# A change to a kernel

A Trainium2 kernel in raw Bass. Each change is traced through the code before it is run; then its result is given, and at the end why.

## The kernel

This version passes the check below. Parts that the changes do not touch are left out, as marked.

~~~python
from contextlib import ExitStack
import concourse.bass as bass
from concourse import mybir
F32 = mybir.dt.float32
BF16 = mybir.dt.bfloat16
I32 = mybir.dt.int32
U32 = mybir.dt.uint32
ALU = mybir.AluOpType
ACT = mybir.ActivationFunctionType
AX = mybir.AxisListType.X
P = 128
BANK = 512
# ... lines 13 to 15 left out
def attention_moe_kernel(nc, x, ctx, Wq, bq, Wk, bk, Wv, bv, Wo, bo, gamma, beta,
                         Wg, W1, W2, W3, Ws1, Ws2, Ws3, out):
    B, S, D = x.shape
    SK = ctx.shape[1]
    HD = Wq.shape[1]
    DH = 64
    NH = HD // DH
    E, _, H = W1.shape
    HS = Ws1.shape[1]
    TOPK = 4
    EPS_LN, EPS_ATT = 1e-5, 1e-3
    T = B * S
    KC = D // P
    HP = HD // P
    HK = NH * SK
    CK = (HK + P - 1) // P
    HKP = CK * P
    BK = B * SK
    HB = BANK // SK
    SB = -(-NH // HB)
    TG = 4
    GT = TG * P
    NT = T // P
    NG = NT // TG
    CAP = 4 * T * TOPK // E
    REG = CAP + P
    DUMMY = E * REG
    TRASH = DUMMY + P
# ... lines 44 to 51 stand in the diff
    EARLY = 5
    assert YPAIRS == NT * GT and NG == 2 * B and KC == 2 and HS == 2 * P and H == P and SB == 3 and BLOCKS <= 2 * P and TG * D == E * E and P % E == 0 and E & (E - 1) == 0
    xt = x.rearrange("b s d -> (b s) d")
    ot = out.rearrange("b s d -> (b s) d")
    lists = nc.dram_tensor("expert_lists", [TRASH + P, ROW], F32, kind="Internal").ap()
    xn2T_d = nc.dram_tensor("xn2T_d", [NG, P, KC * GT], F32, kind="Internal").ap()
    x2_d = nc.dram_tensor("x2_d", [T, D], F32, kind="Internal").ap()
    base_d = nc.dram_tensor("base_d", [T, D], F32, kind="Internal").ap()
    y_d = nc.dram_tensor("y_d", [YROWS, D], F32, kind="Internal").ap()
    with ExitStack() as stack:
        def sb(name, shape, dt=F32, scope=stack):
            return scope.enter_context(nc.sbuf_tensor(name, shape, dt))
        def sem(name):
            return stack.enter_context(nc.semaphore(name))
        big = sb("big", [P, E * EW])
        ew = big[:, :].rearrange("p (e n) -> p e n", e=E)
# ... lines 68 to 71 left out
        VO = avo[:, :, KC * HK:AVO].rearrange("p b (c n) -> p b c n", c=CK)
# ... lines 73 to 77 left out
        before = sb("before", [P, P], BF16)
# ... lines 79 to 84 left out
        block_m = sb("block_m", [P, 2], I32)
        block_e = sb("block_e", [P, 2], I32)
# ... lines 87 to 96 left out
        filler = sb("filler", [P, ROW])
        dummy_rows = sb("dummy_rows", [P, ROW])
# ... lines 99 to 121 left out
        p0.close()
        xin = sb("xin", [P, TG, D])
        xn = sb("xn", [P, TG, D])
        sm = sb("sm", [P, 2, HKP])
        pT = sb("pT", [P, 2, CK, P])
        x2g = (xin[:, :, :], xn[:, :, :])
        xg = pT[:, :, 0:KC * TG, :].rearrange("p i (k c) n -> p i k (c n)", k=KC)
        sg = sm[:, 0, 0:KC * GT].rearrange("p (k n) -> p k n", k=KC)
        sh = sm[:, 1, 0:KC * GT].rearrange("p (k n) -> p k n", k=KC)
        count = sb("count", [P, E])
        fill_at = sb("fill_at", [P, E], I32)
        nblk_i = sb("nblk_i", [P, 2, E], I32)
        nblk = sb("nblk", [P, E])
        upto = sb("upto", [P, E, E])
        blocks_upto = sb("blocks_upto", [P, E])
        past = sb("past", [P, 2, E])
# ... lines 138 to 144 stand in the diff
        ssum = sb("ssum", [P, 2, NH], scope=p1)
        sinv = sb("sinv", [P, 2, NH], scope=p1)
        res = sb("res", [P, TG, D], scope=p1)
        scaled = sb("scaled", [P, TG, D], scope=p1)
        xres = sb("xres", [P, 2, TG, D], scope=p1)
        x2 = sb("x2", [P, 2, TG, D], scope=p1)
        rows = sb("rows", [P, 2, TG, ROW], scope=p1)
        xn2T = sb("xn2T", [P, KC, GT], scope=p1)
        st2 = sb("st2", [P, TG, 6], scope=p1)
        mv2 = sb("mv2", [P, TG, 2], scope=p1)
        nw2 = sb("nw2", [P, 4, TG], scope=p1)
        st3 = sb("st3", [P, TG, 6], scope=p1)
        mv3 = sb("mv3", [P, TG, 2], scope=p1)
        nw3 = sb("nw3", [P, 4, TG], scope=p1)
        nmr3 = sb("nmr3", [P, TG], scope=p1)
        logits = sb("logits", [P, TG, E], scope=p1)
# ... lines 161 to 163 left out
        lexp = sb("lexp", [P, TG, E], scope=p1)
        prob = sb("prob", [P, TG, E], scope=p1)
        top = sb("top", [P, TG, 8], scope=p1)
        topi = sb("topi", [P, TG, 8], U32, scope=p1)
        topf = sb("topf", [P, TG, TOPK], scope=p1)
        onehot = sb("onehot", [P, TG, TOPK, E], scope=p1)
        mask = sb("mask", [P, TG, E], BF16, scope=p1)
        gsum = sb("gsum", [P, E], scope=p1)
        pos = sb("pos", [P, TG, E], scope=p1)
        valid = sb("valid", [P, TG, E], scope=p1)
        base_e = sb("base_e", [P, TG, E], scope=p1)
        slot_e = sb("slot_e", [P, TG, E], scope=p1)
        pairs_e = sb("pairs_e", [P, TG, TOPK, E], scope=p1)
        picked = sb("picked", [P, TG, TOPK, E], scope=p1)
        slotf = sb("slotf", [P, TG, TOPK], scope=p1)
        slot = sb("slot", [P, 2, TG, TOPK], U32, scope=p1)
# ... lines 180 to 189 stand in the diff
        ysum = big[:, 0:2 * TOPK * TG * D].rearrange("p (i k t d) -> p i k t d", i=2, k=TOPK, t=TG)
        final = pT[:, :, 0:TG * D // P, :].rearrange("p i (t c) n -> p i t (c n)", t=TG)
        psum = stack.enter_context(nc.psum_tensor("psum", [P, 8 * BANK], F32))
        def bank(i, n=1):
            return psum[:, i * BANK:(i + n) * BANK]
        scores_ps, pt_ps, o_ps, m_ps = bank(0, 3), bank(3, 3), bank(6), bank(7)
        def head_scores(h0, h1):
            at = h0 // HB * BANK + h0 % HB * SK
            return scores_ps[:, at:at + (h1 - h0) * SK]
        s = {n: sem(n) for n in """consts_raw consts upto_raw upto_ready
            ld_ctx ld_bias ld_wq ld_wk ld_wv ld_wo ld_bc ld_small ld_xs weights ld_base zeroed filled dummy_filled
            p0_psum p0_act p0_dve bo_h_ready bq_ready voT_padded split_step sbias_moved
            ln1_stats ln1_aggr ln1_step ln1_ready ln1g_ready pad_ready
            xn_ready xt_psum xnT_sbuf scores_psum nmax_ready exped inverted probs_ready
            pt_psum pT_sbuf out_psum res_ready res_stats mv2_ready scaled_ready ln2_step xb_ready x2_ready
            x2_stats mv3_ready ln3_step nmr3_ready rows_ready xn2T_psum xn2T_sbuf xn2T_stored
# ... lines 206 to 210 left out
            xbT_psum xbT_sbuf eh_psum eg_ready eh_ready ehT_psum ehT_sbuf yrow_ready eo_psum eo_ready
# ... lines 212 to 217 left out
        ld_x = [sem(f"ld_xblk{i}") for i in range(NX)]
        scattered = [sem(f"scattered{i}") for i in range(NX)]
        ld_x2g = [sem(f"ld_x2g{p}") for p in range(2)]
        base_stored = [sem(f"base_stored{p}") for p in range(2)]
        ld_y = [[sem(f"ld_y{p}_{k}") for k in range(TOPK)] for p in range(2)]
        stored = [sem(f"stored{p}") for p in range(2)]
        def wait(eng, name, n):
            if not isinstance(n, int) or n > 0:
                eng.wait_ge(s[name] if isinstance(name, str) else name, n)
        def counter(eng, name, first, by):
            due = eng.alloc_register(f"due_{name}")
            eng.reg_mov(due, first)
            def wait_due(n):
                if isinstance(n, int):
                    wait(eng, name, n)
                else:
                    eng.wait_ge(s[name], due)
                    eng.reg_add(due, due, by)
# ... lines 236 to 238 left out
        def live(j, p):
            return not isinstance(j, int) or 0 <= 2 * j + p < NG
        def tile_ago(j, p, t, d):
            return (*ago(j, p, -((t - d) // TG)), (t - d) % TG)
        def num(j, p, t=None):
            return j * 2 + p if t is None else j * (2 * TG) + (p * TG + t)
        def wrap(n, size):
            return n % size
        def phase1(eng, step):
            for g in range(2):
                for t in range(TG):
                    step(0, g, t)
            with eng.Fori(1, NG // 2) as j:
                for p in range(2):
                    for t in range(TG):
                        step(j, p, t)
        def drain(step, first, last):
            for n in range(first, last + 1):
                step(NG // 2, n // TG, n % TG)
        def shared_rest(eng, step):
# ... lines 259 to 279 stand in the diff
        products = [("bias",)]
        products += [("ctx", b) for b in range(B)]
        products += [("k", j) for j in range(HP)]
        products += [("sbias",)]
        products += [("v", j) for j in range(HP)]
        products += [("wq", j) for j in range(HP)]
        products += [("a", d, 2 * j + i) for j in range(HP) for d in range(KC) for i in range(2)]
        for d in range(KC):
            products += [("vo", d, h) for h in range(NH)]
            products += [("voT", d, b, c) for b in range(B) for c in range(0, CK, 4)]
        number = {q: i for i, q in enumerate(products)}
        mover = {q: "dve" if i % 2 or q[0] == "sbias" else "act" for i, q in enumerate(products)}
        norm_at = ("vo", 1, 1)
        mover.update({("vo", 1, h): "act" for h in range(2, 8)})
        moved_by = {e: [q for q in products if mover[q] == e] for e in ("act", "dve")}
        def p0_moved(eng, *qs):
            for e in ("act", "dve"):
                last = max((moved_by[e].index(q) for q in qs if mover[q] == e), default=None)
                if last is not None:
                    eng.wait_ge(s["p0_" + e], last + 1)
        def p0_bank(q):
            return bank(number[q] % 8)
        def phase0_over(eng):
            eng.wait_ge(s["ln1_ready"], 1)
            eng.wait_ge(s["sbias_moved"], 16 * 3 * B)
            eng.wait_ge(s["p0_act"], len(moved_by["act"]))
            eng.wait_ge(s["p0_dve"], len(moved_by["dve"]))
        def phase1_over(eng):
            for p in range(2):
                eng.wait_ge(lists_ready[p], 16 * TG * TOPK * NG // 2)
                eng.wait_ge(x2_stored[p], 16 * NG // 2)
            eng.wait_ge(s["xn2T_stored"], 16 * NG)
            eng.wait_ge(s["weights_ready"], NG)
            eng.wait_ge(s["xnT_sbuf"], NT + 1)
        block = stack.enter_context(nc.Block())
        @block.sync
        def _(sp):
# ... lines 317 to 326 left out
            for g in range(NG):
                if g:
                    sp.wait_ge(s["ln1_stats"], g * TG)
                sp.dma_start(xs, xt[g * GT:(g + 1) * GT, :].rearrange("(t p) d -> p t d", p=P)
# ... lines 331 to 336 left out
            def load_x(j, p, t):
                sp.dma_start(xin[:, t, :], xt[bass.ds(wrap(num(j, p, t), NT) * P, P), :]).then_inc(ld_xin[t], 16)
# ... lines 339 to 341 left out
            def load_experts(e0, e1, name):
                for k in range(KC):
                    for i, w in enumerate((W1, W3)):
                        at = (2 * k + i) * H
                        sp.dma_start(ew[:, e0:e1, at:at + H], w[e0:e1, k * P:(k + 1) * P, :].rearrange("e p n -> p e n")
                                     ).then_inc(s[name], 16)
                sp.dma_start(ew[:, e0:e1, 2 * D:3 * D], W2[e0:e1].rearrange("e p n -> p e n")).then_inc(s[name], 16)
# ... lines 349 to 351 left out
            sp.dma_start(lists[DUMMY:DUMMY + P, :], dummy_rows[:, :]).then_inc(s["dummy_filled"], 16)
            phase0_over(sp)
            def step(j, p, t):
# ... lines 355 to 358 left out
                if live(j, p):
                    sp.dma_start(y_d[bass.ds(num(j, p, t) * GT, GT), :].rearrange("(p r) d -> p r d", p=P),
                                 zero[:, :].unsqueeze(1).to_broadcast([P, TG, D])).then_inc(s["zeroed"], 16)
                if t == 2 and live(j, p):
                    wait(sp, "x2_ready", num(*ago(j, p, 1)) * TG)
                    sp.dma_start(xres[:, p, :, :], xt[bass.ds(num(j, p) * GT, GT), :]
                                 .rearrange("(t p) d -> p t d", p=P)).then_inc(ld_xres[p], 16)
                if t == 3 and live(*ago(j, p, 1)):
                    jh, ph = ago(j, p, 1)
                    wait(sp, "x2_ready", (num(jh, ph) + 1) * TG)
                    sp.dma_start(x2_d[bass.ds(num(jh, ph) * GT, GT), :].rearrange("(t p) d -> p t d", p=P),
                                 x2[:, ph, :, :]).then_inc(x2_stored[ph], 16)
                if t == 1 and live(*ago(j, p, 2)):
                    jh, ph = ago(j, p, 2)
                    wait(sp, "xn2T_sbuf", (num(jh, ph) + 1) * 2)
                    sp.dma_start(xn2T_d[bass.ds(num(jh, ph), 1), :, :].rearrange("o p n -> (o p) n"),
# ... lines 375 to 378 left out
            with sp.Fori(1, NG // 2 - 1) as j:
# ... lines 380 to 382 left out
            for t in range(TG):
                step(NG // 2 - 1, 0, t)
            sp.wait_ge(s["scores_psum"], (NT - 2 * TG) * SB)
            sp.wait_ge(s["out_psum"], NT - 2 * TG)
            for t in range(TG):
                load_experts(EARLY + (MIDDLE - EARLY) * t // TG, EARLY + (MIDDLE - EARLY) * (t + 1) // TG, "weights")
                step(NG // 2 - 1, 1, t)
            def store_base(i, p):
                wait(sp, "z_added", (num(i, p) + 1) * 2)
                sp.dma_start(base_d[bass.ds(num(i, p) * GT, GT), :].rearrange("(t p) d -> p t d", p=P), x2g[p]
                             ).then_inc(base_stored[p], 16)
            def load_shared(i, p):
                g = num(i, p)
                wait(sp, "s_psum", (g - 1) * 2)
                sp.dma_start(xg[:, p, :, :], xn2T_d[bass.ds(g, 1), :, :].rearrange("o p (k n) -> (o p) k n", k=KC)
                             ).then_inc(ld_xg[p], 16)
                if not isinstance(i, int) or i:
                    store_base(i - 1, p)
                wait(sp, base_stored[p], i * 16)
                sp.dma_start(x2g[p], x2_d[bass.ds(g * GT, GT), :].rearrange("(t p) d -> p t d", p=P)
# ... lines 403 to 405 left out
            for t in range(TG):
                sp.wait_ge(ld_xin[t], 16 * (NG + 1))
            sp.wait_ge(s["xn_ready"], NT + 2)
            sp.wait_ge(s["xt_psum"], NT + 1)
            sp.wait_ge(s["res_ready"], NT)
            for p in range(2):
                sp.wait_ge(x2_stored[p], 16 * (NG // 2 - p))
            sp.wait_ge(s["xn2T_stored"], 16 * (NG - 1))
            for p in range(2):
                load_shared(0, p)
            sp.wait_ge(s["scores_psum"], NT * SB)
            load_experts(MIDDLE, E, "weights")
            drain(step, 2, 2 * TG - 1)
            load_shared(1, 0)
            load_shared(1, 1)
            sp.wait_ge(x2_stored[1], 16 * NG // 2)
            sp.wait_ge(s["xn2T_stored"], 16 * NG)
            shared_rest(sp, load_shared)
# ... lines 424 to 435 stand in the diff
                store_base(NG // 2 - 1, p)
            for p in range(2):
                sp.wait_ge(base_stored[p], 16 * NG // 2)
            with sp.Fori(1, NG + 1) as i:
                load_turn(i, rows_of(i))
                sp.dma_start(base[:, bass.ds((i - 1) * TG, TG), :], base_d[bass.ds((i - 1) * GT, GT), :]
                             .rearrange("(t p) d -> p t d", p=P)).then_inc(s["ld_base"], 16)
            with sp.Fori(NG + 1, TURNS) as i:
# ... lines 444 to 450 stand in the diff
                                 .rearrange("(t p) d -> p t d", p=P)).then_inc(ld_y[p][k], 16)
            def store_final(i, p):
                wait(sp, "ysum_step", (num(i, p) + 1) * (TOPK * TG))
                sp.dma_start(ot[bass.ds(num(i, p) * GT, GT), :].rearrange("(t p) d -> p t d", p=P), final[:, p, :, :]
                             ).then_inc(stored[p], 16)
            for p in range(2):
                load_y(0, p)
            with sp.Fori(1, NG // 2) as i:
                for p in range(2):
                    store_final(i - 1, p)
                    load_y(i, p)
            for p in range(2):
                store_final(NG // 2 - 1, p)
            for p in range(2):
                sp.wait_ge(stored[p], 16 * NG // 2)
        @block.gpsimd
        def _(pool):
            kw = dict(allow_small_or_imprecise_dtypes=True)
            raw = [pool.memset(ident[:, :], 0.0),
# ... lines 470 to 474 left out
                   pool.iota(iota_e[:, :], [[1, E]], base=0, channel_multiplier=0, **kw),
                   pool.iota(region[:, :], [[REG, E]], base=-TRASH, channel_multiplier=-1, **kw),
                   pool.iota(region0[:, :], [[REG, E]], base=0, channel_multiplier=0, **kw),
                   pool.iota(trash_p[:, :], [[0, 1]], base=TRASH, channel_multiplier=1, **kw),
                   pool.iota(block_m[:, :], [[P, 2]], base=0, channel_multiplier=1),
                   pool.iota(block_i[:, :], [[P, 2]], base=0, channel_multiplier=1, **kw),
                   pool.iota(pair[:, :, :], [[P, TG], [T, TOPK]], base=0, channel_multiplier=1, **kw),
# ... lines 482 to 485 left out
            for rows_sb, at in ((filler, YPAIRS), (dummy_rows, YPAIRS + E * P)):
                pool.iota(rows_sb[:, D:ROW].bitcast(I32), [[P, E]], base=at, channel_multiplier=1
                          ).then_inc(s["consts_raw"], 1)
            pool.affine_select(out=ident[:, :], in_=ident[:, :], compare_op=ALU.not_equal, fill=1.0, base=0,
                               pattern=[[-1, P]], channel_multiplier=1).then_inc(s["consts_raw"], 1)
            pool.affine_select(out=before[:, :], in_=before[:, :], compare_op=ALU.is_gt, fill=0.0, base=0,
# ... lines 492 to 502 left out
            pool.affine_select(out=upto[:, :, :], in_=upto[:, :, :], compare_op=ALU.is_ge, fill=0.0, base=0,
# ... lines 504 to 506 left out
            def step(j, p, t):
                if live(j, p):
                    wait(pool, "inverted", num(j, p, t) + 1)
                    e3 = sm[:, t % 2, 0:HK].rearrange("p (h k) -> p h k", h=NH)
                    pool.tensor_tensor(e3, e3, sinv[:, t % 2, :].unsqueeze(2).to_broadcast([P, NH, SK]), ALU.mult
# ... lines 512 to 518 left out
                if t >= 2 and live(*ago(j, p, 2)):
# ... lines 520 to 524 left out
                    for tt in ((0, 1) if t == 2 else (2, 3)):
                        for k in range(TOPK):
                            pool.indirect_dma_start(
                                out=lists, out_offset=bass.IndirectOffsetOnAxis(ap=slot[:, ph, tt, k:k + 1], axis=0),
                                in_=rows[:, ph, tt, :], in_offset=None).then_inc(lists_ready[ph], 16)
            phase1(pool, step)
            drain(step, 0, 2 * TG - 1)
            pool.wait_ge(s["fill_ready"], 1)
            fill_from = [pool.alloc_register(f"fill{k}") for k in range(E // 4)]
            for e in range(0, E, E // 4):
                pool.reg_load(fill_from, fill_at[0:1, e:e + E // 4])
                for r in fill_from:
                    at = pool.snap(r, min_val=0, max_val=DUMMY - P)
                    pool.dma_start(lists[bass.ds(at, P), :], filler[:, :]).then_inc(s["filled"], 16)
            pool.wait_ge(s["zeroed"], 16 * NT)
            outputs_due = counter(pool, "eo_ready", NX + 1, 1)
            def scatter_block(i, q):
                wait(pool, "yrow_ready", i * NX + (q + 1))
                outputs_due(i * NX + (q + 1))
                pool.indirect_dma_start(
                    out=y_d, out_offset=bass.IndirectOffsetOnAxis(ap=yrow[:, q:q + 1], axis=0),
# ... lines 546 to 552 stand in the diff
            if eng == "act":
                if bias is None:
                    return nc.scalar.activation(dst, src, ACT.Copy)
                return nc.scalar.activation(dst, src, ACT.Identity, bias=bias)
            if bias is None:
                return nc.vector.tensor_copy(dst, src)
            return nc.vector.tensor_scalar(dst, src, bias, None, ALU.add)
        def p0_move(e, q):
            src, kind = p0_bank(q), q[0]
            if kind == "bias":
                return p0_copy(e, biasT[:, :], src[:, 0:NB])
            if kind == "ctx":
                return p0_copy(e, ctxT[:, :, q[1] * SK:(q[1] + 1) * SK],
                               src[:, 0:KC * SK].rearrange("p (k n) -> p k n", k=KC))
            if kind == "wq":
                return p0_copy(e, wqT[:, q[1], :], src[:, 0:D])
# ... lines 569 to 578 left out
            if kind == "voT":
                _, d, b, c = q
# ... lines 581 to 585 left out
        def _(act):
# ... lines 587 to 615 left out
            def step(j, p, t):
# ... lines 617 to 631 left out
                if live(j, p):
# ... lines 633 to 635 left out
                    for h in range(NH):
                        if h % HB == 0:
                            wait(act, "nmax_ready", n * 2 + (1 if h < 2 * HB else 2))
                        last = nc.scalar.activation(sm[:, t % 2, h * SK:(h + 1) * SK], head_scores(h, h + 1), ACT.Exp,
                                                    bias=nmax[:, t % 2, h:h + 1], accum_out=ssum[:, t % 2, h:h + 1])
                        if h % HB == HB - 1 or h == NH - 1:
                            last.then_inc(s["exped"], 1)
# ... lines 643 to 668 left out
            phase1(act, step)
            drain(step, 0, 1)
            def shared_silu(i, p, c):
                g = num(i, p)
                wait(act, "s_gated", (g - 1) * 2 + (c + 1))
                wait(act, "s_psum", g * 2 + (c + 1))
                nc.scalar.activation(sg[:, c, :], bank(c), ACT.Silu).then_inc(s["s_silu"], 1)
            def shared_step(i, p):
                for c in range(KC):
                    shared_silu(i, p, c)
            act.wait_ge(s["pt_psum"], NT * 3)
            shared_step(0, 0)
            drain(step, 2, TG)
            shared_step(0, 1)
            drain(step, TG + 1, 2 * TG - 1)
            shared_step(1, 0)
# ... lines 685 to 700 stand in the diff
            nc.vector.tensor_scalar(w[:, 0, :], var, eps, None, ALU.add).then_inc(s[name], 1)
            after(1)
            nc.vector.tensor_scalar(w[:, 1, :].bitcast(I32), w[:, 0, :].bitcast(I32), 1, None, ALU.logical_shift_right
                                    ).then_inc(s[name], 1)
            after(2)
            nc.vector.tensor_scalar(w[:, 2, :].bitcast(I32), w[:, 1, :].bitcast(I32), -1.0, float(RSQRT_SEED),
                                    ALU.mult, ALU.add).then_inc(s[name], 1)
            for k in range(NEWTON):
                after(3 + 3 * k)
                nc.vector.tensor_tensor(w[:, 3, :], w[:, 2, :], w[:, 2, :], ALU.mult).then_inc(s[name], 1)
                after(4 + 3 * k)
                nc.vector.scalar_tensor_tensor(w[:, 1, :], w[:, 3, :], -0.5, w[:, 0, :], ALU.mult, ALU.mult
                                               ).then_inc(s[name], 1)
                after(5 + 3 * k)
                nc.vector.scalar_tensor_tensor(w[:, 2, :], w[:, 1, :], 1.5, w[:, 2, :], ALU.add, ALU.mult
                                               ).then_inc(s[name], 1)
        @block.vector
        def _(dve):
# ... lines 719 to 740 left out
            for q in products:
                if q[0] == "ctx" and q[1] == B - 1:
# ... lines 743 to 748 left out
                    nc.vector.tensor_scalar(bo_h[:, :], biasT[:, 3 * HP:NB], 1.0 / NH, None, ALU.mult
# ... lines 750 to 762 left out
                if q == norm_at:
# ... lines 764 to 768 left out
                    nc.vector.scalar_tensor_tensor(ln1[:, :, 1], mv1[:, :, 0], -1.0, nw1[:, 2, :], ALU.mult, ALU.mult
                                                   ).then_inc(s["ln1_ready"], 1)
            def group_ln1(j, p):
                wait(dve, "xn_ready", (num(j, p) - 1) * TG)
                nc.vector.tensor_scalar(ln1g[:, p, :, :], ln1[:, bass.ds(wrap(num(j, p), NG) * TG, TG), :], 1.0, None, ALU.mult
# ... lines 774 to 782 left out
            def second_norm(jh, ph):
# ... lines 784 to 787 left out
                for t in range(TG):
                    wait(dve, "mv2_ready", g * TG + (t + 1))
                    wait(dve, "x2_ready", (g - 1) * TG + (t + 1))
                    nc.vector.scalar_tensor_tensor(scaled[:, t, :], res[:, t, :], mv2[:, t, 0:1], gamma_b[:, :],
                                                   ALU.subtract, ALU.mult).then_inc(s["scaled_ready"], 1)
                rsqrt(dve, "ln2_step", g * RSQRT_OPS, mv2[:, :, 1], EPS_ATT, nw2)
            def third_norm(jh, ph):
# ... lines 795 to 797 left out
                for t in range(TG):
# ... lines 799 to 801 left out
                    nc.vector.scalar_tensor_tensor(x2[:, ph, t, :], scaled[:, t, :], nw2[:, 2, t:t + 1],
                                                   xres[:, ph, t, :], ALU.mult, ALU.add).then_inc(s["x2_ready"], 1)
# ... lines 804 to 813 left out
                nc.vector.scalar_tensor_tensor(nmr3[:, :], mv3[:, :, 0], -1.0, nw3[:, 2, :], ALU.mult, ALU.mult
# ... lines 815 to 824 left out
            def choose(jh, ph):
# ... lines 826 to 831 left out
                nc.vector.tensor_tensor(prob[:, :, :], lexp[:, :, :], over_e(linv[:, :]), ALU.mult
# ... lines 833 to 854 left out
                nc.vector.tensor_tensor(pairs_e[:, :, :, :].rearrange("p t k e -> p (t k) e"),
                                        onehot[:, :, :, :].rearrange("p t k e -> p (t k) e"),
                                        pair[:, :, :].rearrange("p t k -> p (t k)").unsqueeze(2)
                                        .to_broadcast([P, TG * TOPK, E]), ALU.mult).then_inc(s["pairs_e_ready"], 1)
# ... lines 859 to 863 left out
                nc.vector.tensor_scalar(pair[:, :, :], pair[:, :, :], float(GT), None, ALU.add).then_inc(s["pair_ready"], 1)
                wait(dve, lists_ready[ph], jh * (16 * TG * TOPK))
                with nc.allow_low_precision(reason="whole numbers, sums of one of them and zeros"):
                    nc.vector.tensor_reduce(rows[:, ph, :, D:ROW].bitcast(I32),
                                            pairs_e[:, :, :, :].rearrange("p t k e -> p t e k"), AX, ALU.add
                                            ).then_inc(s["rows_of_y_ready"], 1)
                nc.vector.tensor_scalar(wtop[:, bass.ds(g * TG, TG), :], top[:, :, 0:TOPK], 1.0, None, ALU.mult
                                        ).then_inc(s["weights_ready"], 1)
            def place(jh, ph):
# ... lines 873 to 880 left out
                nc.vector.tensor_tensor(slot_e[:, :, :], base_e[:, :, :], valid[:, :, :], ALU.mult
                                        ).then_inc(s["slot_e_ready"], 1)
                wait(dve, "slot_e_ready", g + 1)
                nc.vector.tensor_tensor(picked[:, :, :, :], onehot[:, :, :, :],
                                        slot_e[:, :, :].unsqueeze(2).to_broadcast([P, TG, TOPK, E]), ALU.mult
# ... lines 886 to 931 left out
            def shared_gate(i, p):
                g = num(i, p)
                for c in range(KC):
                    wait(dve, "z_psum", g * 2)
                    wait(dve, "s_silu", g * 2 + (c + 1))
                    nc.vector.tensor_tensor(sh[:, c, :], sg[:, c, :], bank(2 + c), ALU.mult).then_inc(s["s_gated"], 1)
            def add_shared(i, p):
                wait(dve, ld_x2g[p], i * 16 + 16)
                for half in range(2):
                    wait(dve, "z_psum", num(i, p) * 2 + (half + 1))
                    x2_half = x2g[p][:, 2 * half:2 * half + 2, :].rearrange("p t d -> p (t d)")
                    nc.vector.tensor_tensor(x2_half, x2_half, bank(4 + half), ALU.add).then_inc(s["z_added"], 1)
# ... lines 944 to 958 left out
            tab_op(nc.vector.memset(tab[:, :], 0))
# ... lines 960 to 967 left out
            tab_op(nc.vector.tensor_tensor(nupto[:, :, :], upto[:, :, :],
                                           nblk[:, :].unsqueeze(1).to_broadcast([P, E, E]), ALU.mult))
# ... lines 970 to 972 left out
            tab_op(nc.vector.tensor_tensor(pastn[:, :, :], past[:, :, :],
                                           nblk[:, :].unsqueeze(1).to_broadcast([P, 2, E]), ALU.mult))
            expert, first, at, row, row1, past_end, turn_e, turned = (tabw[:, i, :] for i in range(8))
            tab_op(nc.vector.tensor_reduce(expert, past[:, :, :], AX, ALU.add))
            tab_op(nc.vector.tensor_reduce(first, pastn[:, :, :], AX, ALU.add))
            tab_op(nc.vector.tensor_tensor(at, block_i[:, :], first, ALU.subtract))
            tab_op(nc.vector.tensor_scalar(row, expert, float(REG), None, ALU.mult))
            tab_op(nc.vector.scalar_tensor_tensor(row1, at, float(P), row, ALU.mult, ALU.add))
            tab_op(nc.vector.tensor_scalar(tabf[:, :, 0], row1, float(DUMMY), None, ALU.min))
            tab_op(nc.vector.tensor_scalar(tabf[:, :, 1], expert, float(E - 1), None, ALU.min))
            tab_op(nc.vector.tensor_scalar(past_end, expert, float(E), None, ALU.is_ge))
            tab_op(nc.vector.tensor_scalar(block_e[:, :], block_m[:, :], E - 1, None, ALU.bitwise_and))
            tab_op(nc.vector.tensor_copy(turn_e, block_e[:, :]))
            tab_op(nc.vector.tensor_tensor(turned, past_end, turn_e, ALU.mult))
            tab_op(nc.vector.scalar_tensor_tensor(tabf[:, :, 2], tabf[:, :, 1], float(D), turned, ALU.add, ALU.subtract))
            shared_step(1, 0)
            dve.wait_ge(s["tab_psum"], 1)
            nc.vector.tensor_copy(tab[:, LAG:LAG + BLOCKS], o_ps[0:3, 0:BLOCKS]).then_inc(s["tab_ready"], 1)
            shared_step(1, 1)
# ... lines 992 to 1018 stand in the diff
                    wait(dve, ld_y[p][k], i * 16 + 16)
                    for t in range(TG):
                        if k:
                            wait(dve, "ysum_step", g * (TOPK * TG) + ((k - 1) * TG + t + 1))
                        if k == TOPK - 1:
                            wait(dve, stored[p], i * 16)
                        out_sb = ysum[:, p, k, t, :] if k < TOPK - 1 else final[:, p, t, :]
                        nc.vector.scalar_tensor_tensor(out_sb, ysum[:, p, k, t, :], wtop[:, bass.ds(g * TG + t, 1), k],
                                                       ysum[:, p, k - 1, t, :] if k else base[:, bass.ds(g * TG + t, 1), :], ALU.mult, ALU.add
                                                       ).then_inc(s["ysum_step"], 1)
            dve.wait_ge(s["ld_base"], 16 * NG)
            for p in range(2):
                sum_group(0, p)
            with dve.Fori(1, NG // 2) as i:
                for p in range(2):
                    sum_group(i, p)
        @block.tensor
        def _(pe):
            mm = nc.tensor.matmul
            def transpose(out, in_):
                n = in_.shape[0]
                return nc.tensor.transpose(out, in_, ident[0:n, 0:n])
            def product(q):
# ... lines 1042 to 1045 left out
                if kind == "ctx":
                    pe.wait_ge(s["ld_ctx"], 16)
                    for k in range(KC):
                        last = transpose(ps[:, k * SK:(k + 1) * SK], ctx_sb[:, q[1], k * P:(k + 1) * P])
                    return last
                if kind == "wq":
                    pe.wait_ge(s["ld_wq"], 16)
                    for k in range(KC):
                        last = transpose(ps[:, k * P:(k + 1) * P], wq_sb[:, k, q[1] * P:(q[1] + 1) * P])
                    return last
                if kind in "kv":
# ... lines 1057 to 1059 left out
                    for k in range(KC):
                        last = mm(ps[:, 0:BK], w_sb[:, k, q[1] * P:(q[1] + 1) * P], ctxT[:, k, :], start=k == 0,
                                  stop=k == KC - 1)
                    return last
                if kind == "sbias":
                    pe.wait_ge(s["bq_ready"], 3)
                    for j in range(HP):
                        p0_moved(pe, ("k", j))
                        last = mm(ps[0:NH, 0:BK], bq_heads[:, j, :], kT[:, j, :], start=j == 0, stop=j == HP - 1)
                    return last
                if kind == "a":
                    _, d, h = q
                    half = slice(h % 2 * DH, (h % 2 + 1) * DH)
                    p0_moved(pe, ("wq", h // 2), ("k", h // 2))
                    return mm(ps[:, 0:BK], wqT[half, h // 2, d * P:(d + 1) * P], kT[half, h // 2, :], start=True,
                              stop=True)
                if kind == "vo":
                    _, d, h = q
# ... lines 1078 to 1080 left out
                    return mm(ps[:, 0:BK], wo_sb[half, h // 2, d * P:(d + 1) * P], vT[half, h // 2, :], start=True,
                              stop=True)
                _, d, b, c = q
                pe.wait_ge(s["voT_padded"], 1)
                p0_moved(pe, *[("vo", d, h) for h in range(NH)])
                for i in range(min(4, CK - c)):
                    last = transpose(ps[:, i * P:(i + 1) * P], voT[:, b, (c + i) * P:(c + i + 1) * P])
                return last
# ... lines 1089 to 1096 left out
            def transpose_x(j, p, t):
                wait(pe, "xn_ready", num(j, p, t) + 1)
                for k in range(KC):
                    last = transpose(pt_ps[:, HKP + k * P:HKP + (k + 1) * P], xn[:, t, k * P:(k + 1) * P])
                return last
# ... lines 1102 to 1104 left out
            def step(j, p, t):
                n = num(j, p, t)
                b = batch(j, p)
                if live(j, p):
                    wait(pe, "xnT_sbuf", n + 1)
                    for c in range(SB):
# ... lines 1111 to 1113 left out
                        for k in range(KC):
                            mm(head_scores(h0, h1), xnT[:, t % 2, k, :], A[:, k, bass.ds(b, 1), cols], start=k == 0,
                               stop=False)
                        mm(head_scores(h0, h1), ones3[:, :], bias3[:, bass.ds(b, 1), cols], start=False, stop=True
# ... lines 1118 to 1120 left out
                def transpose_rows(jr, pr, half):
                    for tt in range(2):
                        for k in range(KC):
                            last = transpose(m_ps[:, (k * 2 + tt) * P:(k * 2 + tt + 1) * P],
                                             rows[:, pr, half * 2 + tt, k * P:(k + 1) * P])
                    last.then_inc(s["xn2T_psum"], 1)
                if t == 1 and live(j2, p2):
# ... lines 1128 to 1130 left out
                    for tt in range(TG):
                        counts = m_ps[:, tt * E:(tt + 1) * E]
                        mm(counts, before[:, :], mask[:, tt, :], start=True, stop=False)
                        for earlier in range(tt):
                            mm(counts, onesb[:, :], mask[:, earlier, :], start=False, stop=False)
                        last = mm(counts, onesb[:, :], before_sum[:, p2, :], start=False, stop=True)
                    last.then_inc(s["prefix_psum"], 1)
# ... lines 1138 to 1147 left out
                if live(jo, po):
                    m = num(jo, po, to)
                    wait(pe, "res_ready", m)
                    for c in range(CK):
                        if c % 4 == 0:
                            wait(pe, "pT_sbuf", m * 3 + (c // 4 + 1))
                        last = mm(o_ps[:, 0:D], pT[:, to % 2, c, :], VO[:, bass.ds(batch(jo, po), 1), c, :],
                                  start=c == 0, stop=c == CK - 1)
                    last.then_inc(s["out_psum"], 1)
# ... lines 1157 to 1160 left out
                if live(jm, pm):
                    m = num(jm, pm, tm)
                    wait(pe, "pT_sbuf", m * 3)
                    wait(pe, "xnT_sbuf", min(m + 3, NT + 1) if isinstance(m, int) else m + 3)
                    wait(pe, "probs_ready", m + 1)
                    for c in range(CK):
                        last = transpose(pt_ps[:, c * P:(c + 1) * P], sm[:, tm % 2, c * P:(c + 1) * P])
                        if c % 4 == 3 or c == CK - 1:
                            last.then_inc(s["pt_psum"], 1)
                if t == 3 and live(jh, ph):
                    wait(pe, "xn2T_sbuf", num(jh, ph) * 2 + 2)
                    for tt in range(TG):
                        for k in range(KC):
                            last = mm(m_ps[:, tt * E:(tt + 1) * E], xn2T[:, k, tt * P:(tt + 1) * P], wg[:, k, :],
                                      start=k == 0, stop=k == KC - 1)
                    last.then_inc(s["logits_psum"], 1)
# ... lines 1177 to 1181 left out
            def s_up(i, p, c):
                g = num(i, p)
                wait(pe, "s_gated", (g - 1) * 2 + (c + 1))
                for n in range(2):
                    for k in range(KC):
                        last = mm(bank(2 * n + c), ws13[:, k, n * HS + c * P:n * HS + (c + 1) * P], xg[:, p, k, :],
                                  start=k == 0, stop=k == KC - 1)
                last.then_inc(s["s_psum"], 1)
            def s_down(i, p):
                g = num(i, p)
                wait(pe, "s_gated", g * 2 + 2)
                for t in range(TG):
                    if t % 2 == 0:
                        wait(pe, "z_added", (g - 1) * 2 + (t // 2 + 1))
                    for c in range(KC):
                        last = mm(bank(4 + t // 2)[:, t % 2 * D:(t % 2 + 1) * D], sh[:, c, t * P:(t + 1) * P],
                                  ws2[:, c, :], start=c == 0, stop=c == KC - 1)
                    if t % 2:
                        last.then_inc(s["z_psum"], 1)
# ... lines 1201 to 1209 left out
            drain(step, 2, TG - 1)
            shared_step(0, 1)
            drain(step, TG, 2 * TG - 1)
            pe.wait_ge(s["earlier_ready"], NG)
            pe.wait_ge(s["pos_sbuf"], NG)
            mm(m_ps[:, 0:E], onesb[:, :], before_sum[:, NG % 2, :], start=True, stop=True).then_inc(s["count_psum"], 1)
            shared_step(1, 0)
            pe.wait_ge(s["res_ready"], NT)
            pe.wait_ge(s["tab_step"], TAB_OPS)
            for n in range(2):
                size = min(P, BLOCKS - n * P)
                last = transpose(o_ps[0:3, n * P:n * P + size], tabf[0:size, n, :])
            last.then_inc(s["tab_psum"], 1)
            shared_step(1, 1)
            shared_rest(pe, shared_step)
            shared_step(NG // 2, 0)
# ... lines 1226 to 1259 stand in the diff
def kernel(**inputs):
    import numpy as _np
    import concourse.bacc as _bacc
    from concourse import mybir as _mybir
    from concourse.bass_utils import run_bass_kernel_spmd as _run
    nc = _bacc.Bacc("TRN2", target_bir_lowering=False, num_devices=1)
    arrays, args = {}, []
    for name in _INS:
        a = _np.ascontiguousarray(inputs[name])
        arrays[f"in_{name}"] = a
        args.append(nc.dram_tensor(f"in_{name}", a.shape, _mybir.dt.from_np(a.dtype), kind="ExternalInput").ap())
    shape = inputs["x"].shape
    args.append(nc.dram_tensor("out_y", shape, _mybir.dt.float32, kind="ExternalOutput").ap())
    attention_moe_kernel(nc, *args)
    r = _run(nc, [arrays], core_ids=[0])
    return r.results[0]["out_y"]
~~~

## The check

Each version is built for the chip and then run in the instruction-level simulator with its race detector on. The run must end, and the outputs must be finite and agree with the reference within bounds. A version can fail by a data race, a semaphore race, a deadlock, NaN or inf, wrong values, a read of memory that it has not written, or a refusal by the build. The simulator fills memory that was never written with NaN and refuses most reads of bytes that still belong to an earlier tile. The race detector takes semaphore waits and drains, with what follows from them, as order. Queue order serves between TensorE's matmuls and transposes, except in the row-tile case below; on another engine it does not order a compute instruction's write after an earlier compute instruction's read, whatever the distance. It also counts as data races, when nothing orders them, two engines on one PSUM bank and 32-partition quadrant, reads included; two matmuls from different row tiles of one tiling mode into one bank and quadrant; and two Pool instructions in which different Q7 cores both read or both write the same 16 partitions, the cores being counted from each operand's start partition. A wait on an engine's compute instruction covers its earlier compute instructions. Most reads of SBUF or PSUM bytes last written under another tensor's name are refused, padding included.

## Change 1, to the kernel above

~~~diff
--- before.py
+++ after.py
@@ -44,8 +44,10 @@
     ROW = D + E
     NX = 8
     BLOCKS = -(-((T * TOPK + E * (P - 1)) // P) // NX) * NX
-    LAG = 3
-    TURNS = BLOCKS // NX
+    AT_UP, AT_HT, LAG = 2, 4, 6
+    NB4 = 4
+    NTURN = 16
+    TURNS = BLOCKS // NTURN
     YPAIRS = TOPK * T
     YROWS = YPAIRS + 2 * E * P
     EW = 3 * D
@@ -138,7 +140,7 @@
         pastn = sb("pastn", [P, 2, E])
         tabw = sb("tabw", [P, 8, 2])
         tabf = sb("tabf", [P, 2, 3])
-        tab = sb("tab", [3, LAG + BLOCKS + NX], I32)
+        tab = sb("tab", [3, LAG + BLOCKS + NTURN], I32)
         p1 = ExitStack()
         xnT = sb("xnT", [P, 2, KC, P], scope=p1)
         nmax = sb("nmax", [P, 2, NH], scope=p1)
@@ -180,10 +182,10 @@
         nupto = scaled[:, :, :].rearrange("p t d -> p (t d)").rearrange("p (e f) -> p e f", e=E)
         p1.close()
         xblk = sb("xblk", [P, NX, ROW])
-        xbT = sb("xbT", [P, 2, KC, P])
+        xbT = sb("xbT", [P, NB4, KC, P])
         eg = sb("eg", [P, 2, H])
-        eh = sb("eh", [P, 2, H])
-        ehT = sb("ehT", [P, 2, P])
+        eh = sb("eh", [P, NB4, H])
+        ehT = sb("ehT", [P, NB4, P])
         eo = sm[:, :, :].rearrange("p i n -> p (i n)")[:, 0:NX * D].rearrange("p (q d) -> p q d", q=NX)
         yrow = sb("yrow", [P, NX], U32)
         base = sb("base", [P, NT, D])
@@ -259,21 +261,22 @@
             with eng.Fori(2, NG // 2) as i:
                 for p in range(2):
                     step(i, p)
-        def turns(eng, stages, order, load_turn=None):
+        def turns(eng, stages, order, n, load_turn=None):
             def turn(i, qs, skip):
                 of_turn = load_turn(i) if load_turn else None
                 for q in qs:
                     for lag in order:
                         if not skip(q, lag):
-                            stages[lag](i + (q - lag) // NX, (q - lag) % NX, of_turn and of_turn(q, lag))
-            turn(0, range(NX), lambda q, lag: q < lag)
-            with eng.Fori(1, TURNS) as i:
-                turn(i, range(NX), lambda q, lag: False)
-            turn(TURNS, range(LAG), lambda q, lag: q >= lag)
+                            stages[lag]((i + (q - lag) // n) * n + (q - lag) % n, (q - lag) % n,
+                                        of_turn and of_turn(q, lag))
+            turn(0, range(n), lambda q, lag: q < lag)
+            with eng.Fori(1, BLOCKS // n) as i:
+                turn(i, range(n), lambda q, lag: False)
+            turn(BLOCKS // n, range(LAG), lambda q, lag: q >= lag)
         def table(eng, name, row, n, max_val):
             regs = [eng.alloc_register(f"{name}{k}") for k in range(n)]
             def load_turn(i):
-                eng.reg_load(regs, tab[row:row + 1, bass.ds(i * NX, n)])
+                eng.reg_load(regs, tab[row:row + 1, bass.ds(i * NTURN, n)])
                 values = [eng.snap(r, min_val=0, max_val=max_val) for r in regs]
                 return lambda q, lag: values[q - lag + LAG] if q - lag + LAG < n else None
             return load_turn
@@ -424,12 +427,12 @@
             sp.wait_ge(s["filled"], 16 * E)
             sp.wait_ge(s["dummy_filled"], 16)
             sp.wait_ge(s["tab_ready"], 1)
-            rows_of = table(sp, "first_row", 0, LAG + NX, DUMMY)
+            rows_of = table(sp, "first_row", 0, LAG + NTURN, DUMMY)
             def load_turn(i, of_turn):
-                for q in range(NX):
-                    wait(sp, "xbT_psum", (i - 1) * NX + (q + 1))
-                    wait(sp, "yrow_ready", (i - 1) * NX + (q + 1))
-                    sp.dma_start(xblk[:, q, :], lists[bass.ds(of_turn(q, 0), P), :]).then_inc(ld_x[q], 16)
+                for q in range(NTURN):
+                    wait(sp, "xbT_psum", i * NTURN + (q + 1 - NX))
+                    wait(sp, "yrow_ready", i * NTURN + (q + 1 - NX))
+                    sp.dma_start(xblk[:, q % NX, :], lists[bass.ds(of_turn(q, 0), P), :]).then_inc(ld_x[q % NX], 16)
             phase1_over(sp)
             load_turn(0, rows_of(0))
             for p in range(2):
@@ -444,7 +447,7 @@
                 load_turn(i, rows_of(i))
             sp.wait_ge(s["eo_psum"], BLOCKS)
             for q in range(NX):
-                sp.wait_ge(scattered[q], 16 * TURNS)
+                sp.wait_ge(scattered[q], 16 * BLOCKS // NX)
             def load_y(i, p):
                 for k in range(TOPK):
                     sp.dma_start(ysum[:, p, k, :, :], y_d[bass.ds(num(i, p) * GT + k * T, GT), :]
@@ -546,7 +549,7 @@
                     in_=eo[:, q, :], in_offset=None).then_inc(scattered[q], 16)
             for q in range(NX):
                 scatter_block(0, q)
-            with pool.Fori(1, TURNS) as i:
+            with pool.Fori(1, BLOCKS // NX) as i:
                 for q in range(NX):
                     scatter_block(i, q)
         def p0_copy(eng, dst, src, bias=None):
@@ -685,16 +688,15 @@
             shared_step(1, 1)
             shared_rest(act, shared_step)
             phase1_over(act)
-            def silu(i, q, _):
-                b = i * NX + q
+            def silu(b, q, _):
                 wait(act, "eh_ready", b - 1)
                 wait(act, "eh_psum", b + 1)
                 nc.scalar.activation(eg[:, q % 2, :], bank(2 + q % 2)[:, 0:H], ACT.Silu).then_inc(s["eg_ready"], 1)
-            def move_eo(i, q, _):
-                wait(act, scattered[q], i * 16)
-                wait(act, "eo_psum", i * NX + (q + 1))
+            def move_eo(b, q, _):
+                wait(act, scattered[q], (b - q) * (16 // NX))
+                wait(act, "eo_psum", b + 1)
                 nc.scalar.activation(eo[:, q, :], bank(6 + q % 2)[:, 0:D], ACT.Copy).then_inc(s["eo_ready"], 1)
-            turns(act, {1: silu, LAG: move_eo}, (1, LAG))
+            turns(act, {AT_UP: silu, LAG: move_eo}, (AT_UP, LAG), NX)
         def rsqrt(dve, name, base, var, eps, w):
             def after(i):
                 dve.wait_ge(s[name], base + i)
@@ -992,27 +994,25 @@
             shared_rest(dve, shared_step)
             shared_step(NG // 2, 0)
             phase1_over(dve)
-            def move_xbT(i, q, col):
-                b = i * NX + q
-                wait(dve, "eh_psum", b - 1)
-                wait(dve, scattered[q], i * 16)
+            def move_xbT(b, q, col):
+                x = q % NX
+                wait(dve, "eh_psum", b + (1 - NB4))
+                wait(dve, scattered[x], (b - x) * (16 // NX))
                 wait(dve, "xbT_psum", b + 1)
-                nc.vector.tensor_copy(xbT[:, q % 2, :, :].rearrange("p k n -> p (k n)"), bank(q % 2)[:, 0:D]
+                nc.vector.tensor_copy(xbT[:, q % NB4, :, :].rearrange("p k n -> p (k n)"), bank(q % 2)[:, 0:D]
                                       ).then_inc(s["xbT_sbuf"], 1)
-                nc.vector.tensor_copy(yrow[:, q:q + 1], xblk[:, q, bass.ds(col, 1)].bitcast(U32)
+                nc.vector.tensor_copy(yrow[:, x:x + 1], xblk[:, x, bass.ds(col, 1)].bitcast(U32)
                                       ).then_inc(s["yrow_ready"], 1)
-            def gate(i, q, _):
-                b = i * NX + q
-                wait(dve, "ehT_psum", b - 1)
+            def gate(b, q, _):
+                wait(dve, "ehT_psum", b + (1 - NB4))
                 wait(dve, "eg_ready", b + 1)
-                nc.vector.tensor_tensor(eh[:, q % 2, :], eg[:, q % 2, :], bank(2 + q % 2)[:, H:2 * H], ALU.mult
+                nc.vector.tensor_tensor(eh[:, q % NB4, :], eg[:, q % 2, :], bank(2 + q % 2)[:, H:2 * H], ALU.mult
                                         ).then_inc(s["eh_ready"], 1)
-            def move_ehT(i, q, _):
-                b = i * NX + q
-                wait(dve, "eo_psum", b - 1)
+            def move_ehT(b, q, _):
+                wait(dve, "eo_psum", b + (1 - NB4))
                 wait(dve, "ehT_psum", b + 1)
-                nc.vector.tensor_copy(ehT[:, q % 2, :], bank(4 + q % 2)[:, 0:P]).then_inc(s["ehT_sbuf"], 1)
-            turns(dve, {0: move_xbT, 1: gate, 2: move_ehT}, (0, 2, 1), table(dve, "y_col", 2, LAG + NX, ROW - 1))
+                nc.vector.tensor_copy(ehT[:, q % NB4, :], bank(4 + q % 2)[:, 0:P]).then_inc(s["ehT_sbuf"], 1)
+            turns(dve, {0: move_xbT, AT_UP: gate, AT_HT: move_ehT}, (0, AT_HT, AT_UP), NTURN, table(dve, "y_col", 2, LAG + NTURN, ROW - 1))
             def sum_group(i, p):
                 g = num(i, p)
                 for k in range(TOPK):
@@ -1226,34 +1226,31 @@
             pe.wait_ge(s["weights"], 16 * (2 * KC + 1) * (TG + 2))
             pe.wait_ge(s["tab_ready"], 1)
             pe.wait_ge(s["z_added"], 2 * NG)
-            def block_T(i, q, _):
-                b = i * NX + q
+            def block_T(b, q, _):
+                x = q % NX
                 wait(pe, "xbT_sbuf", b - 1)
-                wait(pe, ld_x[q], (i + 1) * 16)
+                wait(pe, ld_x[x], (b - x) * (16 // NX) + 16)
                 for k in range(KC):
-                    last = transpose(bank(q % 2)[:, k * P:(k + 1) * P], xblk[:, q, k * P:(k + 1) * P])
+                    last = transpose(bank(q % 2)[:, k * P:(k + 1) * P], xblk[:, x, k * P:(k + 1) * P])
                 last.then_inc(s["xbT_psum"], 1)
-            def block_up(i, q, e):
-                b = i * NX + q
+            def block_up(b, q, e):
                 wait(pe, "eh_ready", b - 1)
                 wait(pe, "xbT_sbuf", b + 1)
                 for k in range(KC):
-                    last = mm(bank(2 + q % 2)[:, 0:2 * H], xbT[:, q % 2, k, :],
+                    last = mm(bank(2 + q % 2)[:, 0:2 * H], xbT[:, q % NB4, k, :],
                               ew[:, bass.ds(e, 1), k * 2 * H:(k + 1) * 2 * H], start=k == 0, stop=k == KC - 1)
                 last.then_inc(s["eh_psum"], 1)
-            def block_hT(i, q, _):
-                b = i * NX + q
+            def block_hT(b, q, _):
                 wait(pe, "ehT_sbuf", b - 1)
                 wait(pe, "eh_ready", b + 1)
-                transpose(bank(4 + q % 2)[:, 0:P], eh[:, q % 2, :]).then_inc(s["ehT_psum"], 1)
-            def block_down(i, q, e):
-                b = i * NX + q
+                transpose(bank(4 + q % 2)[:, 0:P], eh[:, q % NB4, :]).then_inc(s["ehT_psum"], 1)
+            def block_down(b, q, e):
                 wait(pe, "eo_ready", b - 1)
                 wait(pe, "ehT_sbuf", b + 1)
-                mm(bank(6 + q % 2)[:, 0:D], ehT[:, q % 2, :], ew[:, bass.ds(e, 1), 2 * D:3 * D], start=True, stop=True
+                mm(bank(6 + q % 2)[:, 0:D], ehT[:, q % NB4, :], ew[:, bass.ds(e, 1), 2 * D:3 * D], start=True, stop=True
                    ).then_inc(s["eo_psum"], 1)
-            turns(pe, {0: block_T, 1: block_up, 2: block_hT, LAG: block_down}, (0, 1, 2, LAG),
-                  table(pe, "expert", 1, LAG + NX, E - 1))
+            turns(pe, {0: block_T, AT_UP: block_up, AT_HT: block_hT, LAG: block_down}, (0, AT_UP, AT_HT, LAG), NTURN,
+                  table(pe, "expert", 1, LAG + NTURN, E - 1))
 TAB_OPS = 21
 _INS = ["x", "ctx_1024"] + ["L0_xattn_" + n for n in ("Wq", "bq", "Wk", "bk", "Wv", "bv", "Wo", "bo", "gamma", "beta")] \
     + ["L0_ffn_" + n for n in ("Wg", "W1", "W2", "W3", "Ws1", "Ws2", "Ws3")]
~~~

### Trace

1. The hunks, in order.
- Constants: `AT_UP, AT_HT, LAG = 2, 4, 6`, `NB4 = 4`, `NTURN = 16`, `TURNS = BLOCKS // NTURN`.
- `tab` has `LAG + BLOCKS + NTURN` columns.
- `xbT`, `eh` and `ehT` go from 2 to 4 slots; `eg` stays at 2.
- `turns` takes a length `n` and hands each stage a block number `b`; `table` steps by `NTURN`.
- SP: 16 loads a turn into 8 `xblk` slots, and a final wait on `scattered`.
- Pool: the loop bound becomes `BLOCKS // NX`.
- ACT: `silu` and `move_eo` in turns of 8.
- DVE: `move_xbT`, `gate` and `move_ehT` in turns of 16.
- PE: `block_T`, `block_up`, `block_hT` and `block_down` in turns of 16, banks 0 to 7.

2. Does BLOCKS divide by 16? `KC == 2` gives D = 256, and `TG * D == E * E` gives E = 32. `NG == 2 * B` gives T = 1024·B. Then (4096·B + 32·127)//128 = 32B + 31, rounded up to a multiple of 8: 32(B+1). That divides by 16, so TURNS = 2B + 2. SP runs turn 0, then `Fori(1, NG + 1)` for turns 1 to 2B, then `Fori(NG + 1, TURNS)` for the single turn 2B + 1. All BLOCKS are loaded and the last loop is not empty. With B = 2: 96 blocks, 6 turns, NG = 4.

3. Index arithmetic in `turns`. The stage gets (i + (q−lag)//n)·n + (q−lag)%n = i·n + q − lag.
- Turn 0, n = 16, q = 5: lag 0 gives block 5, lag 2 gives 3, lag 4 gives 1, lag 6 is skipped.
- Turn 1, q = 0, lag 6: (1−1)·16 + 10 = 10, slot 10.
- Final turn, q = 0 to 5: lag 6 gives BLOCKS−6 to BLOCKS−1, lag 4 gives BLOCKS−4 to BLOCKS−1, lag 2 gives BLOCKS−2 and BLOCKS−1.

ACT with n = 8 covers the same blocks over BLOCKS/8 turns. Since 8 and 16 are even, `q % 2` is the block's parity on each engine, and `q % NB4` is b mod 4 on PE and DVE. ACT's `eo[:, q]` is b mod 8, which matches Pool's slot.

4. Table. Block i·16 + q − lag sits at column LAG + that block. `values[q - lag + LAG]` after a load from column i·16 is the same column. The largest index is 15 + 6 = 21 < 22. The last load starts at BLOCKS and ends at BLOCKS + 22, exactly the width of `tab`. Columns outside the copied part are zeroed by `memset(tab[:, :], 0)`, and the copy writes `LAG:LAG + BLOCKS`. No unwritten read. Each `reg_load` now fills 22 registers rather than 11 on SP, DVE and PE. The Trainium skill does not say how many an engine has, so this stays an open build risk.

5. SP loads. Block b waits `xbT_psum` ≥ b − 7 and `yrow_ready` ≥ b − 7. For block 8 both are 1: PE has transposed block 0 from slot 0, and DVE has copied its row column. Blocks 0 to 7 have n ≤ 0, skipped by `wait`. In turn 1, q = 3, block 19 needs 12, so block 11 is finished, the previous user of slot 3. PE then waits `ld_x[3]` ≥ (19−3)·2 + 16 = 48: blocks 3, 11 and 19. Only one load per semaphore is in flight, because PE had to pass the previous count before `xbT_psum` rose. That respects the skill page on DMA, where two flights on one semaphore can satisfy a wait early.

6. Can `load_turn(0)` hang, as it now waits for progress before SP reaches `store_base(NG // 2 - 1, p)`? PE needs `weights`, `tab_ready` and `z_added` at 2·NG. The last `z_added` needs `ld_x2g`, issued inside `shared_rest` before this point. The final `store_base` supplies none of those, nor do DVE, ACT or Pool need it for blocks. Pool's `zeroed` increments come from phase 1 and `filled` is Pool's own. Turn 0 can progress.

7. xbT and banks 0, 1. `block_T(b)` waits `xbT_sbuf` ≥ b − 1, so block b−2 has left the bank. `move_xbT(b)` waits `eh_psum` ≥ b − 3, so `block_up(b-4)`, the last reader of slot b%4, is complete. At b = 4 the count is 1. `yrow[x]` is rewritten after `scattered[x]` ≥ (b−x)·2; for b = 21, x = 5 that is 32: blocks 5 and 13 scattered. The next scatter on that semaphore follows this write's `yrow_ready`, so no other increment can meet the wait.

8. Banks 2, 3, `eg` and `eh`. `block_up(b)` waits `eh_ready` ≥ b − 1, so gate b−2 has read the bank, and that gate came after its `silu`. `silu(b)` waits the same count before reusing two-slot `eg`. Do ACT and DVE meet on a bank? `gate(b)` waits `eg_ready` ≥ b + 1, so `silu(b)` is over, and `silu(b+1)` uses the other bank. `silu(b+2)` waits for `block_up(b+2)`, itself after gate b. `gate(b)` waits `ehT_psum` ≥ b − 3, so `block_hT(b-4)` has read `eh[b%4]`. The PSUM page's bank × quadrant rule is met.

9. Banks 4 to 7, `ehT`, `eo`. `block_hT(b)` waits `ehT_sbuf` ≥ b − 1 for its bank and `eh_ready` ≥ b + 1 for data. `move_ehT(b)` waits `eo_psum` ≥ b − 3: `block_down(b-4)` is done with the slot. `block_down(b)` waits `eo_ready` ≥ b − 1. `move_eo(b)` waits `scattered[q]` at 16·(b//8); b = 17 gives (17−1)·2 = 32. Pool's loop makes 12 turns of 8 for B = 2, and `outputs_due` still starts at 9 and steps by 1.

10. Cycles, by slot s.
- PE needs DVE's `move_xbT(s-2)`, `gate(s-4)` and `move_ehT(s-6)`, all of DVE slot s−2, and ACT's `move_eo(s-8)` of slot s−2.
- DVE slot s needs PE slot s or earlier, `silu(s-2)` of ACT slot s, and the scatter of block s−8, whose output left in ACT slot s−2.
- ACT slot s needs PE slot s, DVE slot s−2 and older scatters.

Every edge goes to the same slot along PE → ACT → DVE or to an older slot. No loop closes. The same holds in the short final turn.

11. Space and reused bytes. The additions after `p1.close()` are 2048 + 1024 + 1024 bytes. Tensors there sum to 9216 + 4096 + 1024 + 2048 + 2048 + 32 + 8192·B, which is 34848 for B = 2. The named `p1` tensors `xres`, `x2`, `rows`, `res`, `scaled`, `xn2T`, `xnT` alone are 8192 + 8192 + 9216 + 4096 + 4096 + 4096 + 2048 = 39936. If B is 2 the peak stays in `p1`; B is not printed. `tab` adds 44 bytes outside. The shifted `eg`, `eh`, `ehT` and `base` cover other `p1` bytes. DVE's first write to `xbT` follows `xbT_psum` from PE, queued after PE's phase 1 work, and the `s_silu` waits cover ACT's. ACT's `eg` write follows `eh_psum`; SP's `base` follows `tab_ready` and `phase1_over`. DVE's `nupto` reads precede `tab_ready`. Each new buffer is written under its own name before its read.

12. End. `scattered[q]` at 16·BLOCKS//8 is one scatter per eight blocks, correct for all eight slots, and `eo_psum` ≥ BLOCKS precedes reuse of `big` by `ysum`. The block stages' operands keep their shapes, dtypes and partitions, so their legality is unchanged.

13. Weighing. No printed line yields a race, hang or wrong index. The riskiest new access is the write of `xbT[:, q % NB4]` while `block_up` trails by two slots; it is closed by `wait(dve, "eh_psum", b + (1 - NB4))`. What remains is a build refusal over the 22 table registers or space, neither shown by the code. The forecast is a pass.

Verdict before the run: it passes the check (chance of passing: 77 in 100).

### Result

The version passed the check. It also gave the right result on a Trainium2 chip.

## Why change 1 passed

A near version deadlocked:

~~~text
DeadlockException: Deadlock detected!
simulate(): machine quiescent with 5 timeline(s) still parked — deadlock:
  The program has branches, so an instruction said to be still to come may never run.
  Core 0: DVE is stuck at I-5104 (EventSemaphore, just before kernel.py:1026): ld_base (Sem114) is 0 and must be >= 128. Nothing found on this core adds to it.
  Core 0: ACT is stuck at I-8749 (EventSemaphore, just after kernel.py:698): barrier_Pool_Activation_PE_DVE_SP_release (Sem97) is 0 and must be >= 1. PL I-8758 (EventSemaphore) would add 4, but comes 1 instruction after I-8757, where PL is stuck.
[cut]
~~~

From that version to this one (the hunks that bear on the fault; 6 others are left out):

~~~diff
--- before.py
+++ after.py
@@ -433,9 +434,4 @@
                     wait(sp, "yrow_ready", i * NTURN + (q + 1 - NX))
                     sp.dma_start(xblk[:, q % NX, :], lists[bass.ds(of_turn(q, 0), P), :]).then_inc(ld_x[q % NX], 16)
-                    if q == 0 and (not isinstance(i, int) or i):
-                        for g in range(NG // (TURNS - 1)):
-                            sp.dma_start(base[:, bass.ds(((i - 1) * (NG // (TURNS - 1)) + g) * TG, TG), :],
-                                         base_d[bass.ds(((i - 1) * (NG // (TURNS - 1)) + g) * GT, GT), :]
-                                         .rearrange("(t p) d -> p t d", p=P)).then_inc(s["ld_base"], 16)
             phase1_over(sp)
             load_turn(0, rows_of(0))
@@ -444,5 +440,9 @@
             for p in range(2):
                 sp.wait_ge(base_stored[p], 16 * NG // 2)
-            with sp.Fori(1, TURNS) as i:
+            with sp.Fori(1, NG + 1) as i:
+                load_turn(i, rows_of(i))
+                sp.dma_start(base[:, bass.ds((i - 1) * TG, TG), :], base_d[bass.ds((i - 1) * GT, GT), :]
+                             .rearrange("(t p) d -> p t d", p=P)).then_inc(s["ld_base"], 16)
+            with sp.Fori(NG + 1, TURNS) as i:
                 load_turn(i, rows_of(i))
             sp.wait_ge(s["eo_psum"], BLOCKS)
~~~

The place most easily broken is the split of SP's loads of `base` over turns. DVE waits `dve.wait_ge(s["ld_base"], 16 * NG)`. The message gives that as 128, so NG = 8, and `NG == 2 * B` gives B = 4. Then BLOCKS = 160 and TURNS = 160 // 16 = 10.

This version keeps `with sp.Fori(1, NG + 1) as i:` with one `base` load per trip. Eight trips add 16 each, which gives 128. `Fori(NG + 1, TURNS)` still has its single trip, turn 9, so the halved TURNS leaves room for all eight loads and for every block.

The near version issued the loads inside `load_turn`, under `for g in range(NG // (TURNS - 1))`. That is 8 // 9 = 0, so the Python loop emitted no DMA. The message agrees: `ld_base` "is 0 and must be >= 128" and "Nothing found on this core adds to it". DVE stays at that wait. ACT is shown at the barrier release, likely only a consequence.

The rule comes from the code and the message: the increments issued must reach the count awaited.

The deeper pipeline holds separately. Waits such as `b + (1 - NB4)` protect the four-slot buffers, and `b - 1` still protects the two-bank and `eg` reuse. A version without those waits was not run.

The trace in hindsight. Step 2 decided it: it found TURNS = 2B + 2 and `Fori(1, NG + 1)` covering turns 1 to 2B. It did not count `ld_base`, which is 8 · 16 = 128.

The sizes for "B = 2" in steps 2, 9 and 11 were guesses. B is 4: 160 blocks, 10 turns, 20 Pool turns of 8, and 18464 + 32768 = 51232 bytes, above the 39936 bytes of `p1` tensors named.

Step 10, "Every edge goes to the same slot along PE → ACT → DVE or to an older slot", leaves out SP's loads, `ld_x` to PE; step 5 covers them, and their waits reach back eight blocks.

Step 11's reuse argument rested partly on left-out lines. The result settles the build doubts over 22 registers and space.

To carry over. When loads move into a software-pipelined loop whose trip count changes, evaluate each integer division with the real sizes and check that the increments emitted sum to the final wait.
